# A change to a kernel

A Trainium2 kernel in raw Bass. Each change is traced through the code before it is run; then its result is given, and at the end why.

## The inputs

From the reference program:

~~~python
kernel_name = 'mk_prb_d1_jaxref_r4_3783dc'
_drawn_inputs = setup_inputs
def setup_inputs(seed: int=0):
    np.random.seed(seed)
    _w = jnp.asarray
    def _L0_attn_setup():
        import jax, jax.numpy as jnp
        import numpy as np
        DIM = 256
        H = 16
        HD = DIM // H
        BS = 64
        SPARSITY = 0.95
        SCALE = HD ** (-0.5)
        key = jax.random.key(seed)
        k1, k2, k3 = jax.random.split(key, 3)
        B, N = (2, 512)
        x = jax.random.normal(k1, (B, N, DIM), jnp.float32)
        qkv_w = jax.random.normal(k2, (3 * DIM, DIM), jnp.float32) * DIM ** (-0.5)
        proj_w = jax.random.normal(k3, (DIM, DIM), jnp.float32) * DIM ** (-0.5)
        proj_b = jnp.zeros((DIM,), jnp.float32)
        return {'x': x, 'qkv_w': qkv_w, 'proj_w': proj_w, 'proj_b': proj_b}
    _L0_attn_in = _L0_attn_setup()
    def _L0_ffn_setup():
        import jax, jax.numpy as jnp
        import numpy as np
        B, S, D = (2, 512, 256)
        E, K, F = (16, 2, 128)
        FS = 256
        key = jax.random.key(seed)
        ks = jax.random.split(key, 8)
        def w(k, shape, fan_in):
            return jax.random.normal(k, shape, jnp.float32) / np.sqrt(fan_in).astype(np.float32)
        return {'x': jax.random.normal(ks[0], (B, S, D), jnp.float32), 'Wr': w(ks[1], (D, E), D), 'Wg': w(ks[2], (E, D, F), D), 'Wu': w(ks[3], (E, D, F), D), 'Wd': w(ks[4], (E, F, D), F), 'Sg': w(ks[5], (D, FS), D), 'Su': w(ks[6], (D, FS), D), 'Sd': w(ks[7], (FS, D), FS)}
    _L0_ffn_in = _L0_ffn_setup()
    _d = {'L0_attn_x': _L0_attn_in['x'], 'L0_attn_qkv_w': _L0_attn_in['qkv_w'], 'L0_attn_proj_w': _L0_attn_in['proj_w'], 'L0_attn_proj_b': _L0_attn_in['proj_b'], 'L0_ffn_Wr': _L0_ffn_in['Wr'], 'L0_ffn_Wg': _L0_ffn_in['Wg'], 'L0_ffn_Wu': _L0_ffn_in['Wu'], 'L0_ffn_Wd': _L0_ffn_in['Wd'], 'L0_ffn_Sg': _L0_ffn_in['Sg'], 'L0_ffn_Su': _L0_ffn_in['Su'], 'L0_ffn_Sd': _L0_ffn_in['Sd']}
    _x0 = _d['L0_attn_x']
    _d['L0_attn_x'] = jax.random.normal(jax.random.fold_in(jax.random.key(seed), 1), (16, 512, 256), dtype=_x0.dtype)
    del _x0
    return _d
def setup_inputs(seed=0):
    import zlib
    import numpy as np
    out = dict(_drawn_inputs(seed))
    spreads = {'L0_attn_proj_b': (0.0, 0.1)}
    factors = {}
    for name, (base, spread) in spreads.items():
        noise = np.random.default_rng([zlib.crc32(name.encode()), seed]).standard_normal(out[name].shape)
        drawn = base * np.exp(spread * noise) if base else spread * noise
        out[name] = jnp.asarray(drawn.astype(out[name].dtype))
    for name, factor in factors.items():
        out[name] = (out[name] * factor).astype(out[name].dtype)
    return out
~~~

## The kernel

This version passes the check below. Parts that the changes do not touch are left out, as marked.

~~~python
from contextlib import ExitStack
import concourse.bass as bass
from concourse import mybir
ALU = mybir.AluOpType
ACT = mybir.ActivationFunctionType
AX = mybir.AxisListType.X
F32 = mybir.dt.float32
F32R = mybir.dt.float32r
I32 = mybir.dt.int32
P = 128
MASKED = -float(2 ** 100)
LN_EPS = 1e-5
class Order:
    def __init__(self, engine, sem, base=0):
        self.engine, self.sem, self.base, self.n = engine, sem, base, 0
# ... lines 16 to 18 left out
    def wait(self):
        self.engine.wait_ge(self.sem, self.base + self.n)
# ... lines 21 to 33 stand in the diff
        self.M = self.N // self.BS
        self.TOPK = 2
        most = (self.TOPK * self.T + self.E * (P - 1)) // P
        self.SLOT_TILES = most + most % 2
        self.GATE_LAG, self.DOWN_LAG = 1, 3
def phase_route(nc, sh, dram, keep):
    B, N, D, KD, TB, NT, E = sh.B, sh.N, sh.D, sh.KD, sh.TB, sh.NT, sh.E
    ST = sh.SLOT_TILES
    with ExitStack() as ctx:
        def sb(name, shape, dt=F32):
            return ctx.enter_context(nc.sbuf_tensor(name, shape, dt))
        def ps(name, shape=(P, 512)):
# ... lines 46 to 52 stand in the diff
        msum = [sb(f"msum{i}", [P, TB]) for i in range(2)]
        dif = [sb(f"dif{i}", [P, TB]) for i in range(2)]
# ... lines 55 to 75 left out
        before = sb("before", [P, P])
        ones = sb("ones", [P, P])
        iota_lane = sb("iota_lane", [P, ST], I32)
        ps_xT = [[ps(f"ps_xT{i}_{k}") for k in range(KD)] for i in range(2)]
# ... lines 80 to 82 left out
        iota_made = sem("iota_made")
        pairs_ready = sem("pairs_ready")
# ... lines 85 to 91 stand in the diff
        ident_made = sem("ident_made")
        dve_order = sem("dve_order")
        var_ready = sem("var_ready")
        rstd_ready = sem("rstd_ready")
        xn_ready = sem("xn_ready")
# ... lines 97 to 102 left out
        xn_tok = dram["xn"].rearrange("(b t p) d -> b p t d", p=P, t=TB)
        x_tok = dram["x"].rearrange("b (t p) d -> b p t d", p=P)
        one = lambda ap: ap.rearrange("o p t d -> (o p) t d")
        block = ctx.enter_context(nc.Block())
        HB = B // 2
# ... lines 108 to 126 stand in the diff
            v, r = nc.vector, route
# ... lines 128 to 136 left out
            for j in range(2):
                top, first, hot = r[f"top{j}"], r[f"first{j}"], r[f"hot{j}"]
# ... lines 139 to 145 left out
                    do(v.scalar_tensor_tensor(out=r["rest"][:], in0=hot[:], scalar=-3e38, in1=logit[:],
                                              op0=ALU.mult, op1=ALU.add))
                    left = r["rest"]
            v.tensor_tensor(r["pairs"][:].rearrange("p (e t) -> p t e", e=E), r["hot0"][:], r["hot1"][:],
                            ALU.add).then_inc(pairs_ready, 1)
# ... lines 151 to 165 left out
            do(v.scalar_tensor_tensor(out=r["base"][:], in0=r["begin"][:], scalar=float(P), in1=ahead[:, :, 0],
                                      op0=ALU.mult, op1=ALU.subtract))
# ... lines 168 to 189 left out
            Q, G, W = ST // 2, sh.GATE_LAG, sh.DOWN_LAG
            do(v.scalar_tensor_tensor(out=r["pair"][:, W:W + Q], in0=by_pair[:, :, 1], scalar=float(E),
                                      in1=by_pair[:, :, 0], op0=ALU.mult, op1=ALU.add))
            do(v.scalar_tensor_tensor(out=keep["experts"][:], in0=r["pair"][:, 0:Q + W], scalar=float(E * E),
                                      in1=r["pair"][:, W - G:W - G + Q + W], op0=ALU.mult, op1=ALU.add))
# ... lines 195 to 199 left out
        def _(pool):
            nc.gpsimd.iota(keep["token"][:], pattern=[[P, NT]], base=0, channel_multiplier=1).then_inc(iota_made, 1)
            nc.gpsimd.iota(route["iota_ei"][:], pattern=[[1, E]], base=0, channel_multiplier=0).then_inc(iota_made, 1)
            nc.gpsimd.iota(route["iota_ji"][:], pattern=[[1, ST]], base=0, channel_multiplier=0).then_inc(iota_made, 1)
            nc.gpsimd.memset(route["one"][:], 1.0).then_inc(iota_made, 1)
            nc.gpsimd.memset(route["pair"][:], 0.0).then_inc(iota_made, 1)
            nc.gpsimd.iota(iota_lane[:], pattern=[[1, ST]], base=0, channel_multiplier=0).then_inc(iota_made, 1)
# ... lines 207 to 218 left out
            nc.gpsimd.affine_select(out=keep["ident"][:], in_=keep["ident"][:], compare_op=ALU.not_equal, fill=1.0,
                                    base=0, pattern=[[-1, P]], channel_multiplier=1).then_inc(ident_made, 1)
            nc.gpsimd.affine_select(out=before[:], in_=before[:], compare_op=ALU.is_gt, fill=0.0,
                                    base=0, pattern=[[1, P]], channel_multiplier=-1).then_inc(ident_made, 1)
            pool.wait_ge(const_made, 3)
            def step(b, i):
                pool.wait_ge(var_ready, b + 1)
                nc.gpsimd.tensor_tensor(rstd[i][:], vare[i][:], minus_half[:], ALU.pow).then_inc(rstd_ready, 1)
            with pool.Fori(0, HB) as h:
                for i in range(2):
                    step(2 * h + i, i)
# ... lines 230 to 240 stand in the diff
                nc.vector.tensor_tensor(dif[i][:], s[:, :, 1], s[:, :, 4], ALU.subtract)
                nc.vector.tensor_tensor(msum[i][:], s[:, :, 1], s[:, :, 4], ALU.add)
                order.done(nc.vector.tensor_tensor(m2[i][:], s[:, :, 2], s[:, :, 5], ALU.add))
                order.wait()
                nc.vector.tensor_scalar(mean[i][:], msum[i][:], 0.5, None, ALU.mult)
                order.done(nc.vector.tensor_tensor(dif2[i][:], dif[i][:], dif[i][:], ALU.mult))
                order.wait()
                order.done(nc.vector.scalar_tensor_tensor(out=var[i][:], in0=dif2[i][:], scalar=D / 4.0,
                                                          in1=m2[i][:], op0=ALU.mult, op1=ALU.add))
# ... lines 250 to 262 stand in the diff
                dve.wait_ge(l_in_psum, b + 1)
                nc.vector.tensor_copy(logit[:, bass.ds(b * TB, TB), :],
# ... lines 265 to 278 stand in the diff
            route_pairs(Order(dve, dve_order, B * ORDERED))
        @block.tensor
        def _(pe):
            pe.wait_ge(ident_made, 5)
            pe.wait_ge(wr_here, 16)
            def transpose_x(b, i, first):
                pe.wait_ge(xn_ready, b + 1)
# ... lines 286 to 308 left out
            def step(b, i):
                if not (isinstance(b, int) and b < 2):
                    logits_by_token(b - 2, i, isinstance(b, int) and b < 4)
                if not (isinstance(b, int) and b < 1):
                    router(b - 1, 1 - i, isinstance(b, int) and b < 3)
                if not (isinstance(b, int) and b >= B):
                    transpose_x(b, i, isinstance(b, int) and b < 2)
# ... lines 316 to 326 left out
                nc.tensor.matmul(ps_before[c][:], before[:], route["pairs"][:, cols], start=True, stop=True)
                last = nc.tensor.matmul(ps_all[c][:], ones[:], route["pairs"][:, cols], start=True, stop=True)
            last.then_inc(counts_in_psum, 1)
        @block.scalar
        def _(act):
            def copy_xT(b, i):
                act.wait_ge(xT_in_psum, b + 1)
                for k in range(KD):
                    nc.scalar.copy(keep["xT"][:, k, bass.ds(b * N, N)], ps_xT[i][k][:]).then_inc(xT_ready, 1)
            def copy_lT(b, i, first):
# ... lines 337 to 339 left out
                nc.scalar.copy(logitT[i][0:E, :], ps_lT[i][0:E, :]).then_inc(lT_ready, 1)
# ... lines 341 to 356 left out
def past(b, n):
    return not isinstance(b, int) or b >= n
def steps(engine, step, total, unroll=2, peeled=None, trailing=0):
    peeled = unroll if peeled is None else peeled
    for b in range(peeled):
        step(b, b % unroll)
    with engine.Fori(peeled // unroll, total // unroll) as h:
        for i in range(unroll):
            step(unroll * h + i, i)
    for b in range(total, total + trailing):
        step(b, b % unroll)
def exact_products(nc, out, lhs, rhs, first=True, last=True):
# ... lines 369 to 372 left out
def phase_shared(nc, sh, dram, keep):
    B, N, D, KD, TB, NT, FS, M = sh.B, sh.N, sh.D, sh.KD, sh.TB, sh.NT, sh.FS, sh.M
    KF = FS // P
    QK = 2 * KD
    ST = sh.SLOT_TILES
    XR = 3
    with ExitStack() as ctx:
        def sb(name, shape, dt=F32):
            return ctx.enter_context(nc.sbuf_tensor(f"sh_{name}", shape, dt))
        def ps(name, shape):
            return ctx.enter_context(nc.psum_tensor(f"sh_{name}", shape, F32))
        def sem(name):
            return ctx.enter_context(nc.semaphore(f"sh_{name}"))
        w_in = sb("w_in", [P, KD, 2, FS])
        wd_in = sb("wd_in", [P, KF, D])
# ... lines 388 to 391 left out
        bias = sb("bias", [P, D])
# ... lines 393 to 407 left out
        table = sb("table", [P, ST])
        ps_gu = [[ps(f"ps_gu{f}{g}", [P, N]) for g in range(2)] for f in range(KF)]
        ps_ring = [ps(f"ps_ring{i}", [P, N]) for i in range(4)]
        w_here, w_high, w_low = sem("w_here"), sem("w_high"), sem("w_low")
        qkv_here, qkv_high, qkv_low = sem("qkv_here"), sem("qkv_high"), sem("qkv_low")
        x_here = [sem(f"x_here{i}") for i in range(XR)]
        part_stored = [sem(f"part_stored{i}") for i in range(XR)]
# ... lines 415 to 420 left out
        v_in_psum, v_ready, v_stored = sem("v_in_psum"), sem("v_ready"), sem("v_stored")
# ... lines 422 to 428 stand in the diff
        @block.sync
        def _(sp):
            for g, w in enumerate((dram["Sg"], dram["Su"])):
                sp.dma_start(w_in[:, :, g, :], w.rearrange("(k p) f -> p k f", p=P)).then_inc(w_here, 16)
            sp.dma_start(keep["qk_w"][:], dram["qkv_wT"].rearrange("(k p) d -> p k d", p=P)).then_inc(qkv_here, 16)
            sp.dma_start(wd_in[:], dram["Sd"].rearrange("(k p) d -> p k d", p=P)).then_inc(w_here, 16)
            sp.dma_start(bias[:], dram["proj_b"].broadcast_to([P, D])).then_inc(w_here, 16)
            sp.dma_start(proj_in[:], dram["proj_wT"].rearrange("(k p) d -> p k d", p=P)).then_inc(qkv_here, 16)
            for b in range(2):
                sp.dma_start(part[b][:], x_tok[b]).then_inc(x_here[b], 16)
            for b in range(B):
                for j in range(QK):
                    g, s = j // 2, j % 2
                    sp.wait_ge(qk_low, QK * b + j + 1)
                    for x in range(2):
                        sp.dma_start(dram["qk"][s, b, g, x], f32(qk_part[j][x][:])).then_inc(qk_stored[j], 16)
                    if j == 0 and b + 2 < B:
                        i = (b + 2) % XR
                        if b >= 1:
                            sp.wait_ge(part_stored[i], 16 * ((b - 1) // XR + 1))
                        sp.dma_start(part[i][:], x_tok[b + 2]).then_inc(x_here[i], 16)
                sp.wait_ge(v_ready, 2 * b + 2)
                sp.dma_start(dram["v"][b], v_out[:]).then_inc(v_stored, 16)
                sp.wait_ge(part_ready, 2 * b + 2)
                sp.dma_start(part_tok[b], part[b % XR][:]).then_inc(part_stored[b % XR], 16)
            for i in range(XR):
                sp.wait_ge(part_stored[i], 16 * len(range(i, B, XR)))
            for j in range(QK):
                sp.wait_ge(qk_stored[j], 32 * B)
# ... lines 458 to 463 stand in the diff
            pool.wait_ge(picked, 1)
            nc.gpsimd.affine_select(out=eye2[:], in_=eye2[:], compare_op=ALU.is_ge, fill=0.0, base=0,
                                    pattern=[[-64, 2], [-8, M]], channel_multiplier=1).then_inc(picked, 1)
            pool.wait_ge(picked, 2)
            nc.gpsimd.affine_select(out=eye2[:], in_=eye2[:], compare_op=ALU.is_ge, fill=0.0, base=7,
                                    pattern=[[64, 2], [8, M]], channel_multiplier=-1).then_inc(picked, 1)
            def add_bias(b):
                i = b % XR
                pool.wait_ge(x_here[i], 16 * (b // XR + 1))
# ... lines 473 to 480 left out
            pool.wait_ge(w_here, 64)
# ... lines 482 to 485 left out
        def _(act):
            def high_x(b):
                if b >= 2:
                    act.wait_ge(v_in_psum, 2 * (b - 1))
                nc.scalar.copy(xh[b % 2][:], keep["xT"][:, :, b * N:(b + 1) * N]).then_inc(xh_ready, 1)
# ... lines 491 to 510 left out
            act.wait_ge(w_here, 64)
            nc.scalar.copy(w_part[0][:], w_in[:]).then_inc(w_high, 1)
# ... lines 513 to 515 left out
            nc.scalar.copy(wd_part[0][:], wd_in[:]).then_inc(w_high, 1)
# ... lines 517 to 530 left out
        def _(dve):
# ... lines 532 to 577 left out
            def take_out(b, o):
# ... lines 579 to 582 left out
                rows = part[i][:, 2 * o:2 * o + 2, :].rearrange("p t d -> p (t d)")
# ... lines 584 to 609 left out
            nc.vector.tensor_copy(keep["table"][:], table[:])
# ... lines 611 to 621 left out
        def _(pe):
            def gate_up(b, f):
# ... lines 624 to 633 left out
            def qk(b, j):
# ... lines 635 to 682 left out
class choose_blocks:
    def __init__(self, nc, sh, dram, keep, sb, sem, ps_mean, ps_score, room):
        self.nc, self.sh, self.dram, self.keep = nc, sh, dram, keep
        self.ps_mean, self.ps_score = ps_mean, ps_score
        BM, M = sh.B * sh.M, sh.M
        self.mean = sb("mean", [P, 2, sh.KD, BM])
        self.q_own = [f32(room[:, 8 + 4 * g:12 + 4 * g]).rearrange("p e k f -> p (e k f)").rearrange(
            "p (b c) -> p b c", b=sh.B) for g in range(sh.KD)]
        self.best = sb("best", [P, sh.B])
        self.kept = sb("kept", [P, sh.B, M])
        self.kept2 = sb("kept2", [P, sh.B, M])
        self.bias = sb("block_bias", [P, sh.B, M])
        self.rows = [sb(f"mask_rows{i}", [P, M, sh.BS]) for i in range(2)]
        self.mean_in_psum, self.mean_ready, self.own_ready = sem("mean_in_psum"), sem("mean_ready"), sem("own_ready")
        self.score_in_psum, self.pick_order, self.bias_ready = sem("score_in_psum"), sem("pick_order"), sem("bias_ready")
        self.rows_ready = sem("rows_ready")
        self.rows_stored = [sem(f"rows_stored{i}") for i in range(2)]
    def tensor(self, pe):
        nc, sh = self.nc, self.sh
        D, KD, B, M = sh.D, sh.KD, sh.B, sh.M
# ... lines 703 to 718 left out
    def tensor_taken(self, pe):
        pe.wait_ge(self.bias_ready, 1)
    def vector_own(self, dve):
        nc, sh = self.nc, self.sh
        B, M, KD = sh.B, sh.M, sh.KD
# ... lines 724 to 735 left out
    def vector_pick(self, dve):
        nc, sh = self.nc, self.sh
        B, M = sh.B, sh.M
# ... lines 739 to 743 left out
        order.done(nc.vector.tensor_tensor(self.kept[:], score, self.best[:].unsqueeze(2).broadcast_to([P, B, M]), ALU.is_ge))
        order.wait()
        order.done(nc.vector.tensor_tensor(self.kept2[:], self.kept[:],
# ... lines 747 to 765 stand in the diff
def phase_experts(nc, sh, dram, keep):
    D, KD, E, F, ST = sh.D, sh.KD, sh.E, sh.F, sh.SLOT_TILES
# ... lines 768 to 773 stand in the diff
        def ps(name, shape):
            return ctx.enter_context(nc.psum_tensor(f"ex_{name}", shape, F32))
        def sem(name):
            return ctx.enter_context(nc.semaphore(f"ex_{name}"))
        w_in = [sb(f"w_in{i}", [P, WC, KD, 2, F]) for i in range(2)]
        wd_in = [sb(f"wd_in{i}", [P, WC, D]) for i in range(2)]
        w_part = [sb(f"w_part{x}", [P, E, KD, 2 * F], F32R) for x in range(2)]
# ... lines 781 to 787 stand in the diff
        th = [sb(f"tanh{i}", [P, 2, F]) for i in range(2)]
        gs = [sb(f"gs{i}", [P, 2, F]) for i in range(2)]
        hid = [sb(f"hid{i}", [P, 2, F]) for i in range(2)]
# ... lines 791 to 794 left out
        ps_gu = [ps(f"ps_gu{i}", [P, 2, 2 * F]) for i in range(2)]
        ps_h = [ps(f"ps_h{i}", [P, 4, P]) for i in range(2)]
        ps_y = [ps(f"ps_y{i}", [P, 2, D]) for i in range(2)]
# ... lines 798 to 804 stand in the diff
            sem("gu_in_psum"), sem("tanh_ready"), sem("gs_ready"), sem("hid_ready"))
        h_in_psum, hh_ready, hl_ready = sem("h_in_psum"), sem("hh_ready"), sem("hl_ready")
        y_in_psum, y_ready = sem("y_in_psum"), sem("y_ready")
        y_stored = [sem(f"y_stored{i}") for i in range(2)]
        CHUNKS = E // WC
        block = ctx.enter_context(nc.Block())
        @block.sync
        def _(sp):
            for c in range(CHUNKS):
# ... lines 814 to 859 stand in the diff
            def step(p, i):
                i = i % 2
                if not (isinstance(p, int) and p >= PAIRS):
                    act.wait_ge(x_in_psum, p + 1)
                    if past(p, 2):
                        act.wait_ge(gu_in_psum, p - 1)
                    nc.scalar.copy(xh[i][:], ps_x[i][:]).then_inc(xh_ready, 1)
                if past(p, 1) and not (isinstance(p, int) and p - 1 >= PAIRS):
                    act.wait_ge(gu_in_psum, p)
                    if past(p, 3):
                        act.wait_ge(gs_ready, p - 2)
                    nc.scalar.activation(th[1 - i][:], ps_gu[1 - i][:, :, 0:F], ACT.Tanh, scale=0.5).then_inc(tanh_ready, 1)
                if past(p, 2) and not (isinstance(p, int) and p - 2 >= PAIRS):
                    act.wait_ge(h_in_psum, p - 1)
                    if past(p, 4):
                        act.wait_ge(y_in_psum, p - 3)
                    nc.scalar.copy(hh[i][:], ps_h[i][:, 0:2, :]).then_inc(hh_ready, 1)
                if past(p, 3):
                    act.wait_ge(y_in_psum, p - 2)
                    if past(p, 5):
                        act.wait_ge(y_stored[1 - i], stored(p))
                    nc.scalar.copy(y[1 - i][:], ps_y[1 - i][:]).then_inc(y_ready, 1)
# ... lines 882 to 896 left out
        def _(dve):
            choice.vector_own(dve)
            for c in range(CHUNKS):
                if c == 2:
                    choice.vector_pick(dve)
                i, experts = c % 2, slice(c * WC, (c + 1) * WC)
# ... lines 903 to 908 left out
            def step(p, i):
                i = i % 2
                if not (isinstance(p, int) and p >= PAIRS):
                    dve.wait_ge(xh_ready, p + 1)
                    nc.vector.tensor_tensor(xl[i][:], ps_x[i][:], f32(xh[i][:]), ALU.subtract).then_inc(xl_ready, 1)
                if past(p, 1) and not (isinstance(p, int) and p - 1 >= PAIRS):
                    dve.wait_ge(tanh_ready, p)
                    nc.vector.scalar_tensor_tensor(out=gs[1 - i][:], in0=th[1 - i][:], scalar=1.0,
                                                   in1=ps_gu[1 - i][:, :, 0:F], op0=ALU.add, op1=ALU.mult).then_inc(gs_ready, 1)
                if past(p, 2) and not (isinstance(p, int) and p - 2 >= PAIRS):
                    dve.wait_ge(hh_ready, p - 1)
                    nc.vector.tensor_tensor(hl[i][:], ps_h[i][:, 0:2, :], f32(hh[i][:]), ALU.subtract).then_inc(hl_ready, 1)
                if past(p, 1) and not (isinstance(p, int) and p - 1 >= PAIRS):
                    dve.wait_ge(gs_ready, p)
                    if past(p, 3):
                        dve.wait_ge(h_in_psum, p - 2)
                    nc.vector.scalar_tensor_tensor(out=hid[1 - i][:], in0=gs[1 - i][:], scalar=0.5,
                                                   in1=ps_gu[1 - i][:, :, F:2 * F], op0=ALU.mult, op1=ALU.mult).then_inc(hid_ready, 1)
            steps(dve, step, PAIRS, unroll=4, peeled=4, trailing=2)
        @block.tensor
        def _(pe):
# ... lines 930 to 941 left out
            def gate_up(p, i, experts):
# ... lines 943 to 972 left out
            def step(p, i):
                inside = not isinstance(p, int) or p < PAIRS
                experts = experts_of(p)
                if inside:
                    transpose_x(p, i)
                i = i % 2
                if past(p, 1) and not (isinstance(p, int) and p - 1 >= PAIRS):
                    gate_up(p - 1, 1 - i, experts[0:2])
                if past(p, 2) and not (isinstance(p, int) and p - 2 >= PAIRS):
                    transpose_h(p - 2, i)
                if past(p, 3):
                    down(p - 3, 1 - i, experts[2:4])
# ... lines 985 to 996 left out
def phase_attention(nc, sh, dram, keep):
    B, N, D, KD, TB, H, HD, M, BS = sh.B, sh.N, sh.D, sh.KD, sh.TB, sh.H, sh.HD, sh.M, sh.BS
    Q = 4
    U = B * Q
    PAIRS = H // 2
# ... lines 1002 to 1005 left out
    LOADS = 16 * 10
# ... lines 1007 to 1013 left out
    with ExitStack() as ctx:
        def sb(name, shape, dt=F32):
            return ctx.enter_context(nc.sbuf_tensor(f"at_{name}", shape, dt))
        def ps(name, shape):
            return ctx.enter_context(nc.psum_tensor(f"at_{name}", shape, F32))
        def sem(name):
            return ctx.enter_context(nc.semaphore(f"at_{name}"))
        stack = [[sb(f"stack{s}{i}", [P, PAIRS, N], F32R) for i in range(2)] for s in range(2)]
# ... lines 1022 to 1026 left out
        o_unit = [sb(f"o_unit{i}", [P, N]) for i in range(2)]
        rec = sb("rec", [P, TB, Q])
        on = [sb(f"on{i}", [P, TB, D]) for i in range(2)]
        on_part = [sb(f"on_part{x}", [P, KD, N], F32R) for x in range(2)]
        part = [sb(f"part{i}", [P, TB, D]) for i in range(2)]
        yg = [sb(f"yg{j}", [P, TB, D]) for j in range(2)]
        stage = [sb(f"stage{j}", [P, TB], I32) for j in range(2)]
# ... lines 1034 to 1040 stand in the diff
        top_here = [sem(f"top_here{i}") for i in range(2)]
        v_here = [sem(f"v_here{i}") for i in range(2)]
# ... lines 1043 to 1046 left out
        staged, added = sem("staged"), sem("added")
# ... lines 1048 to 1053 left out
        def work_of(u, which):
            b, q = u // Q, u % Q
            if b >= 1 and q in (1, 2):
                return "turn" if q == 1 else "final", b - 1, which
# ... lines 1058 to 1069 stand in the diff
                sp.dma_start(rows(1, 2 * HD, HD), k[0]).then_inc(here, 16)
                mask = dram["mask"][b].rearrange("(r m j) n -> r m j n", r=2, j=PAIRS)[r]
                sp.dma_start(f32(stack[1][i][64 * r + MASK0:64 * r + TOP0, pairs, :]), mask[:, pairs, :]).then_inc(here, 16)
            def load_stack(b, g):
                for r in range(2):
                    load_half(b, g, r)
# ... lines 1076 to 1083 left out
            def load_v(b):
                if b >= 2:
                    sp.wait_ge(v_quads, Q * (b - 1))
                sp.dma_start(v_raw[b % 2][:].rearrange("p t h d -> p (t h d)"),
                             dram["v"][b].rearrange("p t d -> p (t d)")).then_inc(v_here[b % 2], 16)
            def load_part(b):
                if b >= 2:
                    sp.wait_ge(out_stored[b % 2], 16 * (b // 2))
                sp.dma_start(part[b % 2][:], part_tok[b]).then_inc(part_here[b % 2], 16)
# ... lines 1093 to 1118 stand in the diff
                    sp.wait_ge(st_in_psum, 8 * Q * b)
                    load_half(b + 1, 1, q)
                if q >= 2 and b + 2 < B:
                    sp.wait_ge(st_in_psum, 8 * (Q * b + 2))
                    load_half(b + 2, 0, q - 2)
                    if q == 2:
                        load_v(b + 2)
                if q == 3 and b >= 1:
                    store_out(b - 1)
            store_out(B - 1)
            for i in range(2):
# ... lines 1130 to 1141 stand in the diff
            def v_quad(u):
# ... lines 1143 to 1149 left out
            def gather_y(b, j):
                if b >= 1:
                    pool.wait_ge(added, 4 * (b - 1) + 2 * j + 2)
                nc.gpsimd.tensor_copy(stage[j][:], keep["slot"][:, j, TB * b:TB * b + TB]).then_inc(staged, 1)
                pool.wait_ge(staged, 2 + 2 * b + j + 1)
                for t in range(TB):
                    nc.gpsimd.indirect_dma_start(
                        out=yg[j][:, t, :], out_offset=None, in_=dram["y"],
                        in_offset=bass.IndirectOffsetOnAxis(ap=stage[j][:, t:t + 1], axis=0)).then_inc(y_here[j], 16)
# ... lines 1159 to 1179 left out
        def _(act):
# ... lines 1181 to 1187 left out
            def take_pv(u):
# ... lines 1189 to 1191 left out
                nc.scalar.copy(o_unit[u % 2][:], ps_pv[:]).then_inc(pv_ready, 1)
# ... lines 1193 to 1219 left out
        def _(dve):
# ... lines 1221 to 1248 left out
            def add_final(b, o):
                dve.wait_ge(added, 4 * (b + 1))
                dve.wait_ge(fin_in_psum, 2 * b + o + 1)
                rows = part[b % 2][:, 2 * o:2 * o + 2, :].rearrange("p t d -> p (t d)")
                v.tensor_tensor(rows, ps_w[:], rows, ALU.add).then_inc(fin_ready, 1)
# ... lines 1254 to 1278 left out
        def _(pe):
# ... lines 1280 to 1284 left out
                    pe.wait_ge(s_max if name == "s" else exp_ready, k + 1)
            def s_pair(k):
                u, t, pi = k // 8, k % 8 // 2, k % 2
                b, q = u // Q, u % Q
# ... lines 1289 to 1295 stand in the diff
                    last = nc.tensor.matmul(ring[place["s", k] % RING][:, r, :],
                                            stack[0][b % 2][rows, 2 * q + pi, t * P:(t + 1) * P],
                                            stack[1][b % 2][rows, 2 * q + pi, :], start=True, stop=True)
                last.then_inc(s_in_psum, 1)
            def st_pair(k):
                u, t, pi = k // 8, k % 8 // 2, k % 2
# ... lines 1302 to 1307 stand in the diff
                    last = nc.tensor.matmul(ring[place["st", k] % RING][:, r, :],
                                            stack[1][b % 2][rows, 2 * q + pi, t * P:(t + 1) * P],
                                            stack[0][b % 2][rows, 2 * q + pi, :], start=True, stop=True)
# ... lines 1311 to 1391 left out
            pv(U - 1, TB - 1)
            o_by_token(U - 1)
            for c in range(KD):
# ... lines 1395 to 1403 stand in the diff
    slots = sh.SLOT_TILES * P
    scratch("xn", [sh.T, sh.D])
    scratch("part", [sh.T, sh.D])
    scratch("y", [slots, sh.D])
    scratch("qk", [2, sh.B, sh.KD, 2, P, sh.N])
    scratch("v", [sh.B, P, sh.TB, sh.D])
    scratch("mask", [sh.B, P, sh.N])
    with ExitStack() as ctx:
        def sb(name, shape, dt=F32):
            return ctx.enter_context(nc.sbuf_tensor(name, shape, dt))
        keep = dict(
# ... lines 1415 to 1420 left out
            table=sb("table", [P, sh.SLOT_TILES], I32),
            token=sb("token", [P, sh.NT], I32),
            weight=sb("weight", [P, 2, sh.NT]),
            experts=sb("experts", [1, sh.SLOT_TILES // 2 + sh.DOWN_LAG], I32),
# ... lines 1425 to 1427 left out
        keep["qk_w"] = sb("qk_w", [P, sh.KD, 3 * sh.D])
# ... lines 1429 to 1434 stand in the diff
            if phases >= 2:
                phase_shared(nc, sh, dram, keep)
        if phases >= 3:
            phase_experts(nc, sh, dram, keep)
        if phases >= 4:
            phase_attention(nc, sh, dram, keep)
def kernel(L0_attn_x, L0_attn_qkv_w, L0_attn_proj_w, L0_attn_proj_b, L0_ffn_Wr, L0_ffn_Wg, L0_ffn_Wu, L0_ffn_Wd,
           L0_ffn_Sg, L0_ffn_Su, L0_ffn_Sd):
    import numpy as np
    import concourse.bacc as bacc
# ... lines 1445 to 1453 stand in the diff
            for n, a in arrays.items()]
    args.append(nc.dram_tensor("out", arrays["in_x"].shape, F32, kind="ExternalOutput").ap())
    build(nc, *args)
    return run_bass_kernel_spmd(nc, [arrays], core_ids=[0]).results[0]["out"]
~~~

## The check

Each version is built for the chip and then run in the instruction-level simulator with its race detector on. The run must end, and the outputs must be finite and agree with the reference within bounds. A version can fail by a data race, a semaphore race, a deadlock, NaN or inf, wrong values, a read of memory that it has not written, or a refusal by the build. The simulator fills memory that was never written with NaN and refuses most reads of bytes that still belong to an earlier tile.

## Change 1, to the kernel above

~~~diff
--- before.py
+++ after.py
@@ -21,13 +21,13 @@
 def f32(ap):
     return ap.bitcast(F32)
 class Shapes:
-    def __init__(self, x, qkv_wT, Wr, Wg, Sg):
+    def __init__(self, x, qkv_wT, Wgu, Sg):
         self.B, self.N, self.D = x.shape
         self.T = self.B * self.N
         self.KD = self.D // P
         self.TB = self.N // P
         self.NT = self.T // P
-        self.E, _, self.F = Wg.shape
+        self.E, self.F = Wgu.shape[1], Wgu.shape[4]
         self.FS = Sg.shape[1]
         self.H, self.HD = 16, self.D // 16
         self.BS = 64
@@ -46,7 +46,8 @@
             return ctx.enter_context(nc.psum_tensor(name, list(shape), F32))
         def sem(name):
             return ctx.enter_context(nc.semaphore(name))
-        x_in = [sb(f"x_in{i}", [P, TB, D]) for i in range(2)]
+        XR = 4
+        x_in = [sb(f"x_in{i}", [P, TB, D]) for i in range(XR)]
         xn = [sb(f"xn{i}", [P, TB, D]) for i in range(2)]
         bn6 = [sb(f"bn6_{i}", [P, TB, 6]) for i in range(2)]
         mean = [sb(f"mean{i}", [P, TB]) for i in range(2)]
@@ -85,7 +86,7 @@
         below_ready = sem("below_ready")
         exp_ready = sem("exp_ready")
         counts_in_psum = sem("counts_in_psum")
-        x_here = [sem(f"x_here{i}") for i in range(2)]
+        x_here = [sem(f"x_here{i}") for i in range(XR)]
         xn_stored = [sem(f"xn_stored{i}") for i in range(2)]
         wr_here = sem("wr_here")
         const_made = sem("const_made")
@@ -108,19 +109,13 @@
         @block.sync
         def _(sp):
             sp.dma_start(wr[:], dram["Wr"].rearrange("(k p) e -> p k e", p=P)).then_inc(wr_here, 16)
-            for i in range(2):
-                sp.dma_start(x_in[i][:], one(x_tok[i:i + 1])).then_inc(x_here[i], 16)
-            def step(b, i, load):
-                ready, at, nxt = sp.snap(b + 1), sp.snap(b), sp.snap(b + 2)
-                sp.wait_ge(xn_ready, ready)
-                sp.dma_start(one(xn_tok[bass.ds(at, 1)]), xn[i][:]).then_inc(xn_stored[i], 16)
-                if load:
-                    sp.dma_start(x_in[i][:], one(x_tok[bass.ds(nxt, 1)])).then_inc(x_here[i], 16)
-            with sp.Fori(0, HB - 1) as h:
-                for i in range(2):
-                    step(2 * h + i, i, True)
-            for i in range(2):
-                step(B - 2 + i, i, False)
+            for b in range(XR):
+                sp.dma_start(x_in[b][:], one(x_tok[b:b + 1])).then_inc(x_here[b], 16)
+            for b in range(B):
+                sp.wait_ge(xn_ready, b + 1)
+                sp.dma_start(one(xn_tok[b:b + 1]), xn[b % 2][:]).then_inc(xn_stored[b % 2], 16)
+                if b + XR < B:
+                    sp.dma_start(x_in[b % XR][:], one(x_tok[b + XR:b + XR + 1])).then_inc(x_here[b % XR], 16)
             for i in range(2):
                 sp.wait_ge(xn_stored[i], 16 * HB)
         def route_pairs(order):
@@ -230,11 +225,12 @@
         @block.vector
         def _(dve):
             ORDERED = 4
-            def stats(b, h, i):
+            def stats(b):
+                i = b % 2
                 order = Order(dve, dve_order, b * ORDERED)
-                dve.wait_ge(x_here[i], 16 * h + 16)
+                dve.wait_ge(x_here[b % XR], 16 * (b // XR + 1))
                 for t in range(TB):
-                    last = nc.vector.bn_stats(bn6[i][:, t, :], x_in[i][:, t, :])
+                    last = nc.vector.bn_stats(bn6[i][:, t, :], x_in[b % XR][:, t, :])
                 order.done(last)
                 order.wait()
                 s = bn6[i]
@@ -250,13 +246,14 @@
                 order.wait()
                 nc.vector.tensor_scalar(vare[i][:], var[i][:], 1.0 / D, LN_EPS, ALU.mult, ALU.add).then_inc(var_ready, 1)
                 assert order.n == ORDERED
-            def norm(b, h, i, first):
+            def norm(b):
+                i = b % 2
                 dve.wait_ge(rstd_ready, b + 1)
-                if not first:
+                if b >= 2:
                     dve.wait_ge(xT_in_psum, b - 1)
-                    dve.wait_ge(xn_stored[i], 16 * h)
+                    dve.wait_ge(xn_stored[i], 16 * (b // 2))
                 for t in range(TB):
-                    last = nc.vector.tensor_scalar(xn[i][:, t, :], x_in[i][:, t, :], mean[i][:, t:t + 1],
+                    last = nc.vector.tensor_scalar(xn[i][:, t, :], x_in[b % XR][:, t, :], mean[i][:, t:t + 1],
                                                    rstd[i][:, t:t + 1], ALU.subtract, ALU.mult)
                 last.then_inc(xn_ready, 1)
             def take_logits(b, i):
@@ -265,14 +262,13 @@
                                       ps_l[i][:].rearrange("p (t e) -> p t e", t=TB)[:, :, 0:E]).then_inc(l_ready, 1)
             LAG = 2
             dve.wait_ge(iota_made, 10)
-            for b in range(LAG):
-                stats(b, b // 2, b % 2)
-                norm(b, b // 2, b % 2, True)
-            with dve.Fori(1, HB) as h:
-                for i in range(2):
-                    stats(2 * h + i, h, i)
-                    norm(2 * h + i, h, i, False)
-                    take_logits(2 * h + i - LAG, i)
+            stats(0)
+            for b in range(B):
+                if b + 1 < B:
+                    stats(b + 1)
+                norm(b)
+                if b >= LAG:
+                    take_logits(b - LAG, b % 2)
             for b in range(B - LAG, B):
                 take_logits(b, b % 2)
             dve.wait_ge(l_ready, B)
@@ -422,7 +418,7 @@
         out_in_psum, xb_ready, part_ready = sem("out_in_psum"), sem("xb_ready"), sem("part_ready")
         lane_ready, token_ready, tile_ready = sem("lane_ready"), sem("token_ready"), sem("tile_ready")
         table_in_psum, table_taken = sem("table_in_psum"), sem("table_taken")
-        picked, own_made = sem("picked"), sem("own_made")
+        picked, own_made, select_made = sem("picked"), sem("own_made"), sem("select_made")
         x_tok = dram["x"].rearrange("b (t p) d -> b p t d", p=P)
         part_tok = dram["part"].rearrange("(b t p) d -> b p t d", p=P, t=TB)
         block = ctx.enter_context(nc.Block())
@@ -458,6 +454,11 @@
             sp.wait_ge(v_stored, 16 * B)
         @block.gpsimd
         def _(pool):
+            nc.gpsimd.memset(keep["select"][:], 1.0).then_inc(select_made, 1)
+            nc.gpsimd.memset(keep["minus"][:], -1.0)
+            pool.wait_ge(select_made, 1)
+            nc.gpsimd.affine_select(out=keep["select"][:], in_=keep["select"][:], compare_op=ALU.is_equal, fill=0.0,
+                                    base=0, pattern=[[1, M], [0, sh.BS]], channel_multiplier=-1)
             nc.gpsimd.memset(eye2[:], 1.0).then_inc(picked, 1)
             for g in range(KD):
                 nc.gpsimd.memset(keep["own"][g][:], 0.0).then_inc(own_made, 1)
@@ -747,19 +748,18 @@
                                            self.keep["eye"][:].unsqueeze(1).broadcast_to([P, B, M]), ALU.max))
         order.wait()
         nc.vector.tensor_scalar(self.bias[:], self.kept2[:], -1.0, -MASKED, ALU.add, ALU.mult).then_inc(self.bias_ready, 1)
-    def gpsimd(self, pool):
+    def gpsimd(self, pool, b):
         nc, sh = self.nc, self.sh
-        pool.wait_ge(self.bias_ready, 1)
-        for b in range(sh.B):
-            if b >= 2:
-                pool.wait_ge(self.rows_stored[b % 2], 16 * (b // 2))
-            nc.gpsimd.tensor_copy(self.rows[b % 2][:],
-                                  self.bias[:, b, :].unsqueeze(2).broadcast_to([P, sh.M, sh.BS])).then_inc(self.rows_ready, 1)
-    def sync(self, sp):
-        for b in range(self.sh.B):
-            sp.wait_ge(self.rows_ready, b + 1)
-            sp.dma_start(self.dram["mask"][b], self.rows[b % 2][:].rearrange("p n c -> p (n c)")).then_inc(
-                self.rows_stored[b % 2], 16)
+        if b == 0:
+            pool.wait_ge(self.bias_ready, 1)
+        if b >= 2:
+            pool.wait_ge(self.rows_stored[b % 2], 16 * (b // 2))
+        nc.gpsimd.tensor_copy(self.rows[b % 2][:],
+                              self.bias[:, b, :].unsqueeze(2).broadcast_to([P, sh.M, sh.BS])).then_inc(self.rows_ready, 1)
+    def sync(self, sp, b):
+        sp.wait_ge(self.rows_ready, b + 1)
+        sp.dma_start(self.dram["mask"][b], self.rows[b % 2][:].rearrange("p n c -> p (n c)")).then_inc(
+            self.rows_stored[b % 2], 16)
     def sync_end(self, sp):
         for i in range(2):
             sp.wait_ge(self.rows_stored[i], 16 * (self.sh.B // 2))
@@ -768,6 +768,7 @@
     PAIRS = ST // 2
     U = 4
     WC = 4
+    ROWS_MADE, ROWS_STORED, ROWS_EVERY = 12, 8, 3
     with ExitStack() as ctx:
         def sb(name, shape, dt=F32):
             return ctx.enter_context(nc.sbuf_tensor(f"ex_{name}", shape, dt))
@@ -781,7 +782,6 @@
         wd_part = [sb(f"wd_part{x}", [P, E, D], F32R) for x in range(2)]
         w_rows = [w[:].rearrange("p e k f -> p (e k) f") for w in w_part]
         table = keep["table"]
-        stage = [sb(f"stage{i}", [P, 2], I32) for i in range(U)]
         xg = [sb(f"xg{i}", [P, 2, D]) for i in range(U)]
         xh = [sb(f"xh{i}", [P, 2 * KD, P], F32R) for i in range(2)]
         xl = [sb(f"xl{i}", [P, 2 * KD, P], F32R) for i in range(2)]
@@ -798,7 +798,6 @@
         choice = choose_blocks(nc, sh, dram, keep, sb, sem, ps_h[0], ps_y[0], w_part[1])
         w_here = [sem(f"w_here{i}") for i in range(2)]
         w_high, w_low = sem("w_high"), sem("w_low")
-        staged = sem("staged")
         xg_here = [sem(f"xg_here{i}") for i in range(U)]
         x_in_psum, xh_ready, xl_ready = sem("x_in_psum"), sem("xh_ready"), sem("xl_ready")
         gu_in_psum, tanh_ready, gs_ready, hid_ready = (
@@ -814,46 +813,37 @@
                 i, experts = c % 2, slice(c * WC, (c + 1) * WC)
                 if c >= 2:
                     sp.wait_ge(w_low, c - 1)
-                for e in range(WC):
-                    for g, w in enumerate((dram["Wg"], dram["Wu"])):
-                        sp.dma_start(w_in[i][:, e, :, g, :],
-                                     w[c * WC + e].rearrange("(k p) f -> p k f", p=P)).then_inc(w_here[i], 16)
-                sp.dma_start(wd_in[i][:], dram["Wd"][experts].rearrange("e f d -> f e d")).then_inc(w_here[i], 16)
-            choice.sync(sp)
-            def step(p, i):
-                i = i % 2
-                at = p * (2 * P) if isinstance(p, int) else sp.snap(p * (2 * P))
-                ready = p + 1 if isinstance(p, int) else sp.snap(p + 1)
-                sp.wait_ge(y_ready, ready)
-                sp.dma_start(dram["y"][bass.ds(at, 2 * P), :].rearrange("(u p) d -> p u d", p=P),
-                             y[i][:]).then_inc(y_stored[i], 16)
-            steps(sp, step, PAIRS, unroll=2, peeled=0)
+                sp.dma_start(w_in[i][:], dram["Wgu"][:, experts]).then_inc(w_here[i], 16)
+                sp.dma_start(wd_in[i][:], dram["Wd"][:, experts]).then_inc(w_here[i], 16)
+            for p in range(PAIRS):
+                sp.wait_ge(y_ready, p + 1)
+                sp.dma_start(dram["y"][2 * P * p:2 * P * (p + 1), :].rearrange("(u p) d -> p u d", p=P),
+                             y[p % 2][:]).then_inc(y_stored[p % 2], 16)
+                b, rest = divmod(p - ROWS_STORED, ROWS_EVERY)
+                if rest == 0 and 0 <= b < sh.B:
+                    choice.sync(sp, b)
             for i in range(2):
                 sp.wait_ge(y_stored[i], 16 * (PAIRS // 2))
             choice.sync_end(sp)
         @block.gpsimd
         def _(pool):
-            def step(p, i):
-                if past(p, U):
+            for p in range(PAIRS):
+                if p >= U:
                     pool.wait_ge(x_in_psum, p - (U - 1))
-                nc.gpsimd.tensor_copy(stage[i][:], table[:, bass.ds(2 * p, 2)]).then_inc(staged, 1)
-                pool.wait_ge(staged, 1)
-                pool.sem_clear(staged)
                 for u in range(2):
+                    tile = 2 * p + u
                     nc.gpsimd.indirect_dma_start(
-                        out=xg[i][:, u, :], out_offset=None, in_=dram["xn"],
-                        in_offset=bass.IndirectOffsetOnAxis(ap=stage[i][:, u:u + 1], axis=0)).then_inc(xg_here[i], 16)
-            for p in range(U):
-                step(p, p)
-            choice.gpsimd(pool)
-            with pool.Fori(1, PAIRS // U) as h:
-                for i in range(U):
-                    step(U * h + i, i)
+                        out=xg[p % U][:, u, :], out_offset=None, in_=dram["xn"],
+                        in_offset=bass.IndirectOffsetOnAxis(ap=table[:, tile:tile + 1], axis=0)).then_inc(
+                            xg_here[p % U], 16)
+                b, rest = divmod(p - ROWS_MADE, ROWS_EVERY)
+                if rest == 0 and 0 <= b < sh.B:
+                    choice.gpsimd(pool, b)
         @block.scalar
         def _(act):
             for c in range(CHUNKS):
                 i, experts = c % 2, slice(c * WC, (c + 1) * WC)
-                act.wait_ge(w_here[i], (2 * WC + 1) * 16 * (c // 2 + 1))
+                act.wait_ge(w_here[i], 2 * 16 * (c // 2 + 1))
                 nc.scalar.copy(w_part[0][:, experts].rearrange("p e k f -> p (e k f)"),
                                w_in[i][:].rearrange("p e k g f -> p (e k g f)"))
                 nc.scalar.copy(wd_part[0][:, experts], wd_in[i][:]).then_inc(w_high, 1)
@@ -1034,7 +1024,8 @@
         ring = [ps(f"ring{i}", [P, 2, N]) for i in range(RING)]
         ps_pv = ps("ps_pv", [P, N])
         ps_w = ps("ps_w", [P, N])
-        consts, const_rows = sem("consts"), [sem(f"const_rows{i}") for i in range(2)]
+        const_rows, minus_rows = ([sem(f"{n}_rows{i}") for i in range(2)] for n in ("const", "minus"))
+        second_here = sem("second_here")
         stack_here = [[sem(f"stack_here{i}{g}") for g in range(KD)] for i in range(2)]
         s_in_psum, s_max, st_in_psum, exp_ready = sem("s_in_psum"), sem("s_max"), sem("st_in_psum"), sem("exp_ready")
         top_in_psum, top_high, top_low = sem("top_in_psum"), sem("top_high"), sem("top_low")
@@ -1058,12 +1049,12 @@
             return None, None, None
         @block.sync
         def _(sp):
-            def load_half(b, g, r):
+            def load_half(b, g, r, j=0, n=4):
                 i = b % 2
-                here = stack_here[i][g]
-                pairs = slice(4 * g, 4 * g + 4)
-                q, k = (dram["qk"][s, b, g].rearrange("x (d r j) n -> r x d (j n)", r=2, j=4)[r] for s in range(2))
-                rows = lambda s, at, n: f32(stack[s][i][64 * r + at:64 * r + at + n, pairs, :]).rearrange("p j n -> p (j n)")
+                here = second_here if j else stack_here[i][g]
+                pairs = slice(4 * g + j, 4 * g + j + n)
+                q, k = (dram["qk"][s, b, g].rearrange("x (d r j) n -> r x d j n", r=2, j=4)[r, :, :, j:j + n] for s in range(2))
+                rows = lambda s, at, n: f32(stack[s][i][64 * r + at:64 * r + at + n, pairs, :])
                 sp.dma_start(rows(0, 0, HD), q[0]).then_inc(here, 16)
                 sp.dma_start(rows(0, HD, 2 * HD), q).then_inc(here, 16)
                 sp.dma_start(rows(1, 0, 2 * HD), k).then_inc(here, 16)
@@ -1093,26 +1084,33 @@
             def store_out(b):
                 sp.wait_ge(fin_ready, 2 * b + 2)
                 sp.dma_start(out_tok[b], part[b % 2][:]).then_inc(out_stored[b % 2], 16)
-            def load_consts(i):
+            def load_select(i):
                 for r in range(2):
                     sp.dma_start(f32(stack[0][i][64 * r + MASK0:64 * r + TOP0, :, :]),
-                                 o_unit[0][0:M, :].unsqueeze(1).broadcast_to([M, PAIRS, N])).then_inc(const_rows[i], 16)
+                                 keep["select"][:].unsqueeze(1).broadcast_to([M, PAIRS, N])).then_inc(const_rows[i], 16)
+            def load_minus(i):
+                for r in range(2):
                     sp.dma_start(f32(stack[1][i][64 * r + TOP0:64 * r + ROWS, :, :]),
-                                 o_unit[1][0:2, :].unsqueeze(1).broadcast_to([2, PAIRS, N])).then_inc(const_rows[i], 16)
-            load_stack(0, 0)
-            sp.wait_ge(consts, 3)
-            load_consts(0)
+                                 keep["minus"][:].unsqueeze(1).broadcast_to([2, PAIRS, N])).then_inc(minus_rows[i], 16)
+            load_select(0)
+            for q in range(2):
+                for r in range(2):
+                    load_half(0, 0, r, 2 * q, 2)
+            load_minus(0)
             load_v(0)
             load_stack(0, 1)
             top_rows(0)
-            load_consts(1)
-            load_v(1)
             load_stack(1, 0)
-            load_stack(1, 1)
             for u in range(U):
                 b, q = u // Q, u % Q
                 if u + 1 < U:
                     top_rows(u + 1)
+                if u == 0:
+                    load_select(1)
+                    load_minus(1)
+                    load_v(1)
+                if u == 1:
+                    load_stack(1, 1)
                 if q == 0:
                     load_part(b)
                 if q < 2 and 1 <= b < B - 1:
@@ -1130,12 +1128,7 @@
                 sp.wait_ge(out_stored[i], 16 * (B // 2))
         @block.gpsimd
         def _(pool):
-            nc.gpsimd.memset(o_unit[0][0:M, :], 1.0).then_inc(consts, 1)
-            nc.gpsimd.memset(o_unit[1][0:2, :], -1.0).then_inc(consts, 1)
             nc.gpsimd.memset(vx[:], 0.0).then_inc(staged, 1)
-            pool.wait_ge(consts, 2)
-            nc.gpsimd.affine_select(out=o_unit[0][0:M, :], in_=o_unit[0][0:M, :], compare_op=ALU.is_equal, fill=0.0,
-                                    base=0, pattern=[[1, M], [0, BS]], channel_multiplier=-1).then_inc(consts, 1)
             pool.wait_ge(staged, 1)
             nc.gpsimd.memset(vx[:, :, :, HD:HD + 1], 1.0).then_inc(staged, 1)
             pool.wait_ge(staged, 2)
@@ -1289,7 +1282,9 @@
                 if k % 16 == 0:
                     pe.wait_ge(stack_here[b % 2][q // 2], LOADS * (b // 2 + 1))
                     if b < 2 and q == 0:
-                        pe.wait_ge(const_rows[b], 16 * 4)
+                        pe.wait_ge(const_rows[b], 16 * 2)
+                elif k == 8:
+                    pe.wait_ge(second_here, LOADS)
                 bank_free(("s", k))
                 for r in range(2):
                     rows = slice(64 * r, 64 * r + TOP0)
@@ -1302,6 +1297,8 @@
                 b, q = u // Q, u % Q
                 if k % 8 == 0:
                     pe.wait_ge(top_here[u % 2], 64 * (u // 2 + 1))
+                    if b < 2 and q == 0:
+                        pe.wait_ge(minus_rows[b], 16 * 2)
                 bank_free(("st", k))
                 for r in range(2):
                     rows = slice(64 * r, 64 * r + ROWS)
@@ -1395,9 +1392,9 @@
                 turn(B - 1, c)
             for o in range(2):
                 final(B - 1, o)
-def build(nc, x, qkv_wT, proj_wT, proj_b, Wr, Wg, Wu, Wd, Sg, Su, Sd, out, phases=9):
-    sh = Shapes(x, qkv_wT, Wr, Wg, Sg)
-    dram = dict(x=x, qkv_wT=qkv_wT, proj_wT=proj_wT, proj_b=proj_b, Wr=Wr, Wg=Wg, Wu=Wu, Wd=Wd, Sg=Sg, Su=Su,
+def build(nc, x, qkv_wT, proj_wT, proj_b, Wr, Wgu, Wd, Sg, Su, Sd, out, phases=9):
+    sh = Shapes(x, qkv_wT, Wgu, Sg)
+    dram = dict(x=x, qkv_wT=qkv_wT, proj_wT=proj_wT, proj_b=proj_b, Wr=Wr, Wgu=Wgu, Wd=Wd, Sg=Sg, Su=Su,
                 Sd=Sd, out=out)
     def scratch(name, shape, dt=F32):
         dram[name] = nc.dram_tensor(f"scratch_{name}", list(shape), dt, kind="Internal").ap()
@@ -1429,6 +1426,8 @@
         keep["x_sum"] = sb("x_sum", [P, sh.KD, sh.B * sh.M])
         keep["own"] = [sb(f"own{g}", [P, 2, sh.H // 2]) for g in range(sh.KD)]
         keep["eye"] = sb("eye", [P, sh.M])
+        keep["select"] = sb("select", [sh.M, sh.N])
+        keep["minus"] = sb("minus", [2, sh.N])
         with ExitStack() as inner:
             keep["xT"] = inner.enter_context(nc.sbuf_tensor("xT_all", [P, sh.KD, sh.T], F32))
             phase_route(nc, sh, dram, keep)
@@ -1445,9 +1444,11 @@
     from concourse.bass_utils import run_bass_kernel_spmd
     qkv = np.asarray(L0_attn_qkv_w)
     by_lane = qkv[:512].reshape(4, 2, 2, 2, 16, 256).transpose(0, 4, 2, 1, 3, 5).reshape(512, 256)
+    E, D, F = np.asarray(L0_ffn_Wg).shape
+    gate_up = np.stack([np.asarray(w).reshape(E, D // P, P, F) for w in (L0_ffn_Wg, L0_ffn_Wu)], 3).transpose(2, 0, 1, 3, 4)
     arrays = dict(x=L0_attn_x, qkv_wT=np.concatenate([by_lane, qkv[512:]]).T, proj_wT=np.asarray(L0_attn_proj_w).T,
-                  proj_b=np.asarray(L0_attn_proj_b).reshape(1, -1), Wr=L0_ffn_Wr, Wg=L0_ffn_Wg, Wu=L0_ffn_Wu,
-                  Wd=L0_ffn_Wd, Sg=L0_ffn_Sg, Su=L0_ffn_Su, Sd=L0_ffn_Sd)
+                  proj_b=np.asarray(L0_attn_proj_b).reshape(1, -1), Wr=L0_ffn_Wr, Wgu=gate_up,
+                  Wd=np.asarray(L0_ffn_Wd).transpose(1, 0, 2), Sg=L0_ffn_Sg, Su=L0_ffn_Su, Sd=L0_ffn_Sd)
     arrays = {f"in_{n}": np.ascontiguousarray(a) for n, a in arrays.items()}
     nc = bacc.Bacc("TRN2", target_bir_lowering=False, num_devices=1)
     args = [nc.dram_tensor(n, a.shape, mybir.dt.from_np(a.dtype), kind="ExternalInput").ap()
~~~

### Trace

1. Hunks in diff order.
 - `Shapes` takes E and F from `Wgu`.
 - Route: `x_in` and `x_here` go from 2 to 4; the sync loop is unrolled; `stats`/`norm` use `b % XR`, and `stats(b + 1)` moves ahead of `norm(b)`.
 - Shared: semaphore `select_made`; Pool fills `keep["select"]` and `keep["minus"]`.
 - `choose_blocks.gpsimd` and `.sync` become one call per b.
 - Experts: `stage` and `staged` go; weights load with two DMAs per chunk; mask rows interleave with gathers and y stores; the ACT wait is 32 per chunk.
 - Attention: `consts` goes; `minus_rows` and `second_here` arrive; `load_half` takes j and n; loads are reordered; PE waits change.
 - `build` and the host arrays carry `Wgu` and a transposed `Wd`.

2. Host layout. Each of Wg and Wu is reshaped to [16, 2, 128, 128], stacked at axis 3 and transposed to [p 128, E 16, k 2, g 2, F 128]. `shape[1]` = 16 and `shape[4]` = 128. `w_in` is [P, 4, 2, 2, 128], the shape of `Wgu[:, experts]`, with d = k*128 + p as before. Wd becomes [F, E, D], matching `wd_in` [P, 4, 256]. The array order x, qkv_wT, proj_wT, proj_b, Wr, Wgu, Wd, Sg, Su, Sd equals the signature of `build`.

3. Route, x ring. Sync loads 0..3, then at b waits `xn_ready >= b+1` and loads b+4 into slot b%4. Could `stats(b)` or `norm(b)` still read the slot? `xn_ready` comes from the last `norm(b)` instruction, and VectorE is strict FIFO with `stats(b)` earlier. For b=0 the load of 4 follows `norm(0)`; b=11 loads 15; b=12 loads nothing. DVE waits 16*(b//4+1): b=5 waits 32 on `x_here[1]`, b=15 waits 64 on `x_here[3]`. Each load on a semaphore follows the consumption of the one before, so increments do not mix.

4. Route, two-deep statistics. The order is stats(0), stats(1), norm(0), stats(2), norm(1), logits and so on. Does stats(2) overwrite `vare[0]` while Pool reads it? norm(0) waited `rstd_ready >= 1`, and that increment is Pool's completion on `vare[0]`. Does Pool's step(2) overwrite `rstd[0]` under norm(0)? It waits `var_ready >= 3`, raised by stats(2), queued after norm(0), with ordered waits in between. `mean[0]` is rewritten only after `order.wait()` in stats(2), also behind norm(0). norm(0)'s read of `mean[0]` follows Pool's reply to stats(0), whose final instruction came after two order waits beyond the mean write. The `dve_order` bases 0, 4, 8 ... 60 still follow issue order, and `route_pairs` begins at 64.

5. Route, `xn` and progress. norm(2) waits `xT_in_psum >= 1` and `xn_stored[0] >= 16`; norm(15) waits 15 and 16*7. Those are batch b-2 transposed and stored. PE's step(b) runs logits(b-2), router(b-1), transpose(b), while DVE runs norm(b), then take_logits(b-2). stats(b+1) adds only an x load dependency: stats(5) needs load 5, issued after `xn_ready >= 2`, already reached. No cycle appears. The final sync wait 16*8 equals 8 stores per slot.

6. Shared phase. `memset` on `select` increments `select_made`; Pool waits 1; `affine_select` rewrites it in place. That is the wait between these two dependent Pool instructions. `minus` is touched once. Neither last write increments anything. Who reads them? Attention's SP DMAs, two blocks later, past block ends; the DVE write of `keep["table"]`, also without an increment, is handed to a later phase the same way. The pattern gives 1 where j == partition over [8, 8*64], as `o_unit[0][0:M]` held.

7. Experts, gather. `table` is I32 [P, 144], written in the shared block, and nothing rewrites it here; `table[:, tile:tile+1]` reaches 143 at p=71 (most = 18416//128 = 143, rounded to 144, PAIRS 72). p=4 waits `x_in_psum >= 1` before refilling `xg[0]`; p=71 waits 68, which is pair 67, the previous user of slot 3. `xg_here` still gets 32 per pair. Dropping `staged` leaves no waiter on it in the printed code.

8. Experts, weights. Per chunk `w_here[i]` gets two DMAs, 32. ACT waits 32, 32, 64, 64 for c = 0..3. The refill at c=2 waits `w_low >= 1`, as before. The DVE conversion lines are left out and unchanged by the diff.

9. Experts, rows: can sync and Pool block each other? Pool makes row b at p = 12+3b (12 to 57, under 72), sync stores it at p = 8+3b (8 to 53). Sync at p=8 has passed `y_ready >= 9`, then waits `rows_ready >= 1`. Pool reaches p=12 with `x_in_psum >= 9`, met once pair 8 was transposed, which precedes its y. Middle, b=7: sync sits at p=29, Pool needs `x_in_psum >= 30`, pair 29 transposed, already true. Last, b=15: sync at 53, Pool at 57 needs 54, met. Pool's `rows_stored` wait for b=2 is 16, from sync's p=8 store; for b=15 it is 112, row 13, stored at sync p=47, which needs of Pool only gathers and the rows up to 13 (made by p=51), all issued before p=57. `bias_ready` comes from DVE at chunk 2, before its pair steps. `sync_end` still sees 8 per slot. Closed without a cycle.

10. Attention, split load. `load_half` has five DMAs. For b=0, g=0: j=0 twice gives 160 on `stack_here[0][0]`; j=2 twice gives 160 on `second_here`. Unit q uses pairs 2q and 2q+1: u=0 uses 0,1, u=1 uses 2,3. PE waits 160 at k=0 and `second_here >= 160` at k=8, the first k of u=1. Source [2, 16, 2, 512] against destination [32, 2, 512] has equal element counts in the same order; the old pair [2, 16, 2048] and [32, 2048] also differed in rank. The `n` inside `rows` is its own argument; `pairs` is computed outside.

11. Constant rows. `load_select` sends 2 DMAs, 32 on `const_rows[i]`; `load_minus` 2, 32 on `minus_rows[i]`. s reads rows up to TOP0 and waits 32 on const; st reads up to ROWS and waits 32 on minus at u=0 and u=4. Select goes to stack[0] MASK0:TOP0, minus to stack[1] TOP0:ROWS; the halves and mask rows are disjoint from them.

12. Moved loads. After `top_rows(1)`: select, minus and v of batch 1; after `top_rows(2)`: stack(1,1). `top_rows(1)` needs scores of u=1, whose data is issued earlier; `top_rows(2)` needs `stack_here[0][1]`, issued before the loop. s of u=4 needs stack(1,0) and select(1), both issued before `top_rows(4)` at u=3. u=6 needs stack(1,1), issued at u=1. The batch 2 refill at u=2 waits `st_in_psum >= 16`, so units 0 and 1 are finished, including pairs 2 and 3 from `second_here`.

13. Space. Route grows 8 KiB and every phase 4 KiB per partition. Many allocations are left out, so a total cannot be formed. Attention shows 64 KiB of stacks and about 36 KiB of printed 4 and 2 KiB buffers; nothing printed nears 208 KiB.

14. Forecast. No printed path yields a fault. The riskiest new access is PE's read of pairs 2 and 3 at u=1, closed by `pe.wait_ge(second_here, LOADS)`; the row interleave is closed by Pool needing `x_in_psum` 9+3b, `bias_ready` and the earlier `rows_stored` counts, all met as in step 9. What remains is unseen space and DMA shape handling. A pass is expected.

Verdict before the run: it passes the check (chance of passing: 83 in 100).

### Result

The version passed the check. It also gave the right result on a Trainium2 chip.

## Why change 1 passed

A near version failed with a semaphore race:

~~~text
SemaphoreRace: PE (I-11435) waits for semaphore $200 at_stack_here00 >= 160, which can be met by SP (I-6381) (incremented it to 16), SP (I-6382) (incremented it to 32), SP (I-6383) (incremented it to 48), SP (I-6384) (incremented it to 64), SP (I-6385) (incremented it to 80), SP (I-6386) (incremented it to 96), SP (I-6387) (incremented it to 112), SP (I-6388) (incremented it to 128), SP (I-6389) (incremented it to 144), SP (I-6390) (incremented it to 160) and also by SP (I-6386) (incremented it to 96), SP (I-6387) (incremented it to 112), SP (I-6388) (incremented it to 128), SP (I-6389) (incremented it to 144), SP (I-6390) (incremented it to 160), SP (I-6391) (incremented it to 176), SP (I-6 [cut]
~~~

From that version to this one:

~~~diff
--- before.py
+++ after.py
@@ -1026,4 +1026,5 @@
         ps_w = ps("ps_w", [P, N])
         const_rows, minus_rows = ([sem(f"{n}_rows{i}") for i in range(2)] for n in ("const", "minus"))
+        second_here = sem("second_here")
         stack_here = [[sem(f"stack_here{i}{g}") for g in range(KD)] for i in range(2)]
         s_in_psum, s_max, st_in_psum, exp_ready = sem("s_in_psum"), sem("s_max"), sem("st_in_psum"), sem("exp_ready")
@@ -1051,5 +1052,5 @@
             def load_half(b, g, r, j=0, n=4):
                 i = b % 2
-                here = stack_here[i][g]
+                here = second_here if j else stack_here[i][g]
                 pairs = slice(4 * g + j, 4 * g + j + n)
                 q, k = (dram["qk"][s, b, g].rearrange("x (d r j) n -> r x d j n", r=2, j=4)[r, :, :, j:j + n] for s in range(2))
@@ -1279,14 +1280,10 @@
                 u, t, pi = k // 8, k % 8 // 2, k % 2
                 b, q = u // Q, u % Q
-                twice = b % 2 == 0 and q < 2
-                if k == 0:
-                    pe.wait_ge(stack_here[0][0], LOADS)
-                    pe.wait_ge(const_rows[0], 16 * 2)
+                if k % 16 == 0:
+                    pe.wait_ge(stack_here[b % 2][q // 2], LOADS * (b // 2 + 1))
+                    if b < 2 and q == 0:
+                        pe.wait_ge(const_rows[b], 16 * 2)
                 elif k == 8:
-                    pe.wait_ge(stack_here[0][0], 2 * LOADS)
-                elif k % 16 == 0:
-                    pe.wait_ge(stack_here[b % 2][q // 2], LOADS * (b // 2 + (2 if twice else 1)))
-                    if b == 1 and q == 0:
-                        pe.wait_ge(const_rows[1], 16 * 2)
+                    pe.wait_ge(second_here, LOADS)
                 bank_free(("s", k))
                 for r in range(2):
~~~

The easiest place to break is the split load of batch 0, group 0. `load_half(0, 0, r, 2 * q, 2)` runs four times with five DMAs of 16 each, so 320 in all, while PE wants to start unit 0 after the first 160.

The line that keeps it right is `here = second_here if j else stack_here[i][g]`. The two j=0 calls put exactly 160 on `stack_here[0][0]`; the two j=2 calls put 160 on `second_here`. PE waits `LOADS` on the first at k=0 and `pe.wait_ge(second_here, LOADS)` at k=8, where unit 1 begins to read pairs 2 and 3. Each wait then needs every increment that had been issued on its semaphore.

The near version sent all 320 to one semaphore. Its message says `at_stack_here00 >= 160` can be met by I-6381 to I-6390, and also by a set that starts at I-6386 and includes I-6391. The ten are likely the DMAs of the first pair half, and I-6391 the first of the second. PE could therefore start before I-6381 to I-6385 had landed. The DMA skill page gives the same rule for two DMAs in flight that share a semaphore. Later refills of this semaphore wait on `st_in_psum`, hence behind PE's earlier waits.

The trace in hindsight. The forecast was right. Step 10 decided it: it counted 160 on `stack_here[0][0]` and 160 on `second_here` and matched both waits. It did not say why one shared semaphore would fail.

Step 5 is false in part: norm(15) "waits 15 and 16*7". The code has `dve.wait_ge(xT_in_psum, b - 1)`, so the first value is 14; 16*7 is right. Step 4 also lists logits straight after norm(1); with `if b >= LAG` the first `take_logits` follows stats(3) and norm(2), which does not change its conclusions.

Step 13 formed no space total, and step 8 rested on left-out DVE conversion lines. The pass settles the space doubt and, for the simulator, the DMA shape doubt of step 14. The hand-over of `select` and `minus` without an increment in step 6 rests on the block ends, and the checker raised nothing there.

To carry over. When a load is split so that a consumer can start on its first part, check that every increment on that semaphore which the early wait does not count is ordered after that wait or after the increments it counts; otherwise DMAs of a second part on the same semaphore can fill the count.
